# A change to a kernel

A Trainium2 kernel in raw Bass. Each change is traced through the code before it is run; then its result is given, and at the end why.

## The inputs

From the reference program:

~~~python
kernel_name = 'mk_early_fusion_embed_d1_tok_img768_r4_2b1ecd'
~~~

The reference program's inputs, by name, type and shape:

~~~text
x: float32 [64, 3, 224, 224]
x_txt: int32 [64, 32]
L0_tok_ln_gamma: float32 [3840]
L0_tok_ln_beta: float32 [3840]
L0_tok_W: float32 [3840, 192]
L0_tok_b: float32 [192]
L0_txt_tok_table: float32 [50257, 192]
L0_txt_pos_table: float32 [16, 192]
L0_txt_carry_W: float32 [192, 192]
L0_attn_Wqkv_w: float32 [576, 192]
L0_attn_Wqkv_b: float32 [576]
L0_attn_Wproj_w: float32 [192, 192]
L0_attn_Wproj_b: float32 [192]
L0_ffn_w1: float32 [768, 192]
L0_ffn_g1: float32 [192]
L0_ffn_w2: float32 [192, 768]
L0_ffn_g2: float32 [768]
~~~

## The kernel

This version passes the check below. Parts that the changes do not touch are left out, as marked.

~~~python
import itertools
import math
from contextlib import ExitStack
import concourse.bass as bass
from concourse import mybir
F32 = mybir.dt.float32
BF16 = mybir.dt.bfloat16
F16 = mybir.dt.float16
I32 = mybir.dt.int32
ALU = mybir.AluOpType
ACT = mybir.ActivationFunctionType
AX_X = mybir.AxisListType.X
IMAGES, CH, SIDE, PATCH = 64, 3, 224, 16
GRID = SIDE // PATCH
IMG_TOK, TXT_TOK, DIM = GRID * GRID, 32, 192
TOK = IMG_TOK + TXT_TOK
SHIFTS = 5
PATCH_DIM = PATCH * PATCH * SHIFTS * CH
HEADS, HD = 12, 16
HIDDEN = 4 * DIM
BASE = 16
ROWS_A = 8
TA = ROWS_A * GRID
TBI = IMG_TOK - TA
TB = TOK - TA
HALF = DIM // 2
GROUPS, PER = 3, 4
OFFS = PATCH // 2
LO, UP = CH * (PATCH + 2), 64
EDGE = CH * PATCH // OFFS
HI = UP + LO + EDGE
SK = TOK + TB
NCH = HIDDEN // 128
MAGIC16 = 1536.0
MAGIC32 = 12582912.0
NEG = -4.0e10
EPS_LN, EPS_RMS = 1e-5, 1e-6
LIMIT, ROWB, TEXT, V_SETUP = 23, 30, 33, 37
WIDE = HIDDEN + 4
EARLY = 4
RAW_ROWS = 112
N_W = HIDDEN * DIM
MULT = 2 * OFFS
C_F32 = 128 + 128 + MULT + 1
PAIR = 2
STEPS = HEADS // PAIR
Q_SPAN = 32768.0
C_SEL = GROUPS * TB
BLOCKS = 4
C_TRI = C_SEL + BLOCKS * TB
C_MASK = C_TRI + 96 + TB
DENS = GROUPS * TOK
SPREAD = 18
def build(nc, x, x_txt, tok_b, table, g1, g2, shift_w, gam_beta, q_w, carry_t, pos_t, pos_rows, proj_w, w1_t, w2_t,
          cf, cb, out):
    ctx = ExitStack()
    with ctx:
        def sb(name, shape, dt=F32):
            return ctx.enter_context(nc.sbuf_tensor(name, shape, dt))
        def sem(name):
            return ctx.enter_context(nc.semaphore(name))
# ... lines 62 to 72 left out
        low_rows = consts[:, 256 + MULT:C_F32]
        maskc = sb("maskc", [128, C_MASK], BF16)
        sel = maskc[:, 0:C_SEL].rearrange("p (g k) -> p g k", g=GROUPS)
        tri = maskc[:, C_SEL:C_TRI].rearrange("p (b k) -> p b k", b=BLOCKS)
        place = maskc[:, C_TRI:C_MASK]
        nmax = sb("nmax", [128, 2, 128], BF16)
        ident_b = sb("ident_b", [128, 128], BF16)
# ... lines 80 to 93 left out
        wp_pad = sb("wp_pad", [128, GROUPS, DIM])
# ... lines 95 to 105 left out
        den_rows = nc.dram_tensor("den_rows", (PER * SPREAD, DENS // SPREAD), F32, kind="Internal").ap()
        g1_b = sb("g1_b", [128, DIM])
        g2_b = sb("g2_b", [128, HIDDEN])
# ... lines 109 to 112 left out
        idx = sb("idx", [128, IMAGES * TXT_TOK // 128], I32)
# ... lines 114 to 117 left out
        def part(base, lo, n):
            return base[:, lo:lo + n]
        W_ALL = OFFS * DIM
# ... lines 121 to 135 left out
        posr = part(rden_f, 384, DIM)
        cb_f = part(probs[:, :, :, :].rearrange("p a b c -> p (a b c)"), IMAGES * TXT_TOK // 128 * DIM, C_MASK)
        probs_f = probs[:, :, :, :].rearrange("p a b c -> p (a b c)")
        N_G = IMAGES * TXT_TOK // 128
        gath = part(probs_f, 0, N_G * DIM).rearrange("p (g d) -> p g d", d=DIM)
        gel = part(probs_f, 0, 4 * WIDE).rearrange("p (b t d) -> p b t d", b=2, t=2)
        q2 = part(probs_f, 4 * WIDE, HIDDEN).bitcast(F16).rearrange("p (t d) -> p t d", t=2)
# ... lines 143 to 149 left out
        ps = ctx.enter_context(nc.psum_tensor("ps", [128, 8, 512], F32))
# ... lines 151 to 154 left out
        def bank16(b, n, dt):
            return ps[:, b, 0:n // 2].bitcast(dt)
        s_const = sem("constants_loaded")
        s_small = sem("small_weights_loaded")
        s_ffg = sem("projection_and_gains_loaded")
        s_gam = sem("gamma_and_beta_loaded")
        s_wsrc = [sem(f"patch_weights_loaded{i}") for i in range(SHIFTS)]
        s_ffw = sem("ffn_weights_loaded")
        s_abs = sem("ffn_weights_summed")
        s_beta = sem("beta_products_ready")
        s_weff = sem("patch_weights_ready")
        s_idx = sem("token_ids_loaded")
        s_gath = sem("text_rows_gathered")
        s_text = [sem(f"text_rows_placed{i}") for i in range(2)]
        s_late = sem("later_text_rows_ready")
        s_vset = sem("vector_setup_step")
        s_tset = sem("tensor_setup_step")
        s_pad = sem("pixels_cleared")
        s_x = [sem(f"pixels_loaded{i}") for i in range(2)]
        s_side = sem("side_pixels_ready")
        s_pix = sem("even_pixels_regrouped")
        s_odd = sem("odd_pixels_regrouped")
# ... lines 177 to 234 left out
        f_vc = sem("vector_chain_ffn")
        s_apart = {eng: sem(f"waits_apart_{name}") for eng, name in ((nc.vector, "vector"), (nc.gpsimd, "pool"), (nc.scalar, "scalar"))}
        block = ctx.enter_context(nc.Block())
        PAIRS = IMAGES // 2
        XDMA = 5
        ADDS = 3
        MXR = 3
        OCS = 2
        V_FRONT = 5
        SHIFT_ORDER = (0, 3, 4, 1, 2)
        N_SMALL = 5
        S1_ROUNDS = [(0, 0, 3), (1, 0, 2), (1, 2, 3)]
        def after(eng, s, value):
            if not (isinstance(value, int) and value <= 0):
                eng.wait_ge(s, value)
        def apart(eng):
            eng.sem_inc(s_apart[eng], 1)
        def hcols(n, tile):
            return bass.ds(n * (2 * DIM) + tile * DIM, DIM)
        @block.sync
        def _(sp):
            sp.dma_start(consts[:, :], cf).then_inc(s_const, 16)
            sp.dma_start(cb_f, cb).then_inc(s_const, 16)
            with nc.allow_non_contiguous_dma("token ids, once"):
                for k in range(4):
                    sp.dma_start(idx[32 * k:32 * k + 32, :],
                                 x_txt.rearrange("(g k) t -> k t g", k=4)[k]).then_inc(s_idx, 16)
            sp.dma_start(part(o_f, 0, 2 * SHIFTS * OFFS), gam_beta).then_inc(s_gam, 16)
            def load_shift(s):
                sp.dma_start(wraw[s].rearrange("p m d -> p (m d)"), shift_w[s]).then_inc(s_wsrc[s], 16)
            def load_pixels(n, par):
                base = UP * par
                buf = xpix[:, :].rearrange("p (h w) -> p h w", h=GRID)
                rows = x[bass.ds(n, 1)].rearrange("a c (h i) w -> (a c) i h w", i=PATCH)
                for c in range(CH):
                    sp.dma_start(buf[base + PATCH * c:base + PATCH * (c + 1), :, :], rows[c]).then_inc(s_x[par], 16)
                sp.dma_start(buf[base + 48:base + 51, 1:GRID, :],
                             rows[:, PATCH - 1, 0:GRID - 1, :]).then_inc(s_x[par], 16)
                sp.dma_start(buf[base + 51:base + 54, 0:GRID - 1, :],
                             rows[:, 0, 1:GRID, :]).then_inc(s_x[par], 16)
            def place_sides(m, par):
                sp.wait_ge(s_side, m + 1)
                for half, shift in ((0, 1), (1, 0)):
                    row = UP * half + LO
                    sp.dma_start(pix[row:row + EDGE, par, :, shift:IMG_TOK],
                                 side[UP * par:UP * par + CH * PATCH, half, 0:IMG_TOK - shift]).then_inc(s_place, 16)
            load_shift(SHIFT_ORDER[0])
            load_shift(SHIFT_ORDER[1])
            sp.dma_start(wqT[0:RAW_ROWS], q_w).then_inc(s_small, 16)
            sp.dma_start(carryT[0:HALF], carry_t).then_inc(s_small, 16)
            sp.dma_start(posTr[0:HALF], pos_t).then_inc(s_small, 16)
            sp.dma_start(posn, pos_rows).then_inc(s_small, 16)
            sp.dma_start(rowb[0:1, 0:DIM], tok_b.rearrange("(a d) -> a d", a=1)).then_inc(s_small, 16)
            sp.wait_ge(s_pad, 1)
            load_pixels(0, 0)
            for s in SHIFT_ORDER[2:]:
                load_shift(s)
            load_pixels(1, 1)
            sp.dma_start(wp_pad[:, :, :].rearrange("p g d -> p (g d)"), proj_w).then_inc(s_ffg, 16)
            sp.dma_start(g1_b[:, :], g1.partition_broadcast(128)).then_inc(s_ffg, 16)
            sp.dma_start(g2_b[:, :], g2.partition_broadcast(128)).then_inc(s_ffg, 16)
            def place_text(chunk, lo, hi):
                for k in range(4):
                    dst = h_all[TBI:TB, :].rearrange("p (g k t d) -> p g k t d", k=4, t=2, d=DIM)[:, lo:hi, k, 1, :]
                    sp.dma_start(dst, gath[32 * k:32 * k + 32, lo:hi, :]).then_inc(s_text[chunk], 16)
            def next_pixels(m, par):
                sp.wait_ge(s_pix, 2 * (m + 1))
                sp.wait_ge(s_odd, 2 * (m + 1))
                load_pixels(m + 2, par)
            def turn_denominators(n):
                sp.wait_ge(s_oc, OCS * (n + 1))
                sp.dma_start(den[:, :], o_sb[HD:128:32, :, :].rearrange("p g k -> p (g k)")
                             .rearrange("p (s k) -> p s k", s=SPREAD)).then_inc(s_den, 16)
                sp.wait_ge(s_rc, n + 1)
                sp.dma_start(den_rows, den_inv[:, :]).then_inc(s_row, 16)
                sp.wait_ge(s_row, 16 * (n + 1))
                after(sp, s_at, n)
                for j in range(PER):
                    src = den_rows[SPREAD * j:SPREAD * (j + 1), :].rearrange("s k -> (s k)")
                    sp.dma_start(rden[32 * j:32 * j + 32, :, :].rearrange("p g k -> p (g k)"),
                                 src.partition_broadcast(32)).then_inc(s_sh, 16)
            place_sides(0, 0)
            next_pixels(0, 0)
            place_sides(1, 1)
            sp.wait_ge(s_vset, TEXT)
            place_text(0, 0, EARLY)
            place_sides(2, 0)
            next_pixels(1, 1)
            sp.wait_ge(s_late, 1)
            place_text(1, EARLY, N_G)
            place_sides(3, 1)
            next_pixels(2, 0)
            def step_images(n, par, place=True, load=True):
                turn_denominators(n)
                if place:
                    place_sides(n + 4, par)
                if load:
                    next_pixels(n + 3, 1 - par)
# ... lines 333 to 345 left out
            with sp.Fori(0, IMAGES) as n:
                sp.wait_ge(f_y, n + 1)
                for tile, (lo, hi) in enumerate(((0, TA), (TA, TOK))):
                    sp.dma_start(out[bass.ds(n, 1), lo:hi, :].rearrange("a t d -> (a t) d"),
                                 y[0:hi - lo, tile, :]).then_inc(f_out, 16)
            sp.wait_ge(f_out, 32 * IMAGES)
        @block.gpsimd
        def _(pool):
            for clear in (xpix[:, :], side[:, :, :], pix[:, :, :, :]):
                nc.gpsimd.memset(clear, 0.0).then_inc(s_pad, 1)
            pool.wait_ge(s_idx, 64)
            for g in range(N_G):
                nc.gpsimd.indirect_dma_start(out=gath[:, g, :], out_offset=None, in_=table,
                                             in_offset=bass.IndirectOffsetOnAxis(ap=idx[:, g:g + 1], axis=0)
                                             ).then_inc(s_gath, 16)
            def sides(m, par, count):
                pool.wait_ge(s_x[par], 16 * XDMA * count)
                after(pool, s_place, 32 * m)
                rows = slice(UP * par, UP * par + CH * PATCH)
                pixels = xpix[rows, :].rearrange("p (h w) -> p h w", h=GRID)[:, :, PATCH - 1:SIDE - 1]
                apart(pool)
                nc.gpsimd.tensor_copy(side[rows, :, :].rearrange("p s (h w) -> p s h w", h=GRID)[:, :, :, 0:GRID - 1],
                                      pixels.rearrange("p h (w e) -> p e h w", e=PATCH)[:, 0:2]).then_inc(s_side, 1)
                pool.wait_ge(s_side, m + 1)
            def add_squares(m):
                pool.wait_ge(s_sq, m + 1)
                after(pool, s_stat, m)
                for k, (out_, a, b) in enumerate(((xsq[0:HI, 0:4, :], xsq[0:HI, 0:4, :], xsq[0:HI, 4:8, :]),
                                                  (xsq[0:HI, 0:2, :], xsq[0:HI, 0:2, :], xsq[0:HI, 2:4, :]),
                                                  (ssq_sb[0:HI, :], xsq[0:HI, 0, :], xsq[0:HI, 1, :]))):
                    nc.gpsimd.tensor_tensor(out_, a, b, ALU.add).then_inc(s_ssq, 1)
                    pool.wait_ge(s_ssq, ADDS * m + k + 1)
            def patch_roots(m):
                pool.wait_ge(s_fvar, m + 1)
                nc.gpsimd.tensor_tensor(front_st[:, 8:10], front_st[:, 6:8], expo[:, 0:2],
                                        ALU.pow).then_inc(s_frstd, 1)
            def norm_roots(m):
                pool.wait_ge(s_lvar, m + 1)
                nc.gpsimd.tensor_tensor(ln_st[:, 18:20], ln_st[:, 16:18], expo[:, 0:2],
                                        ALU.pow).then_inc(s_lrstd, 1)
            def row_roots(m):
                pool.wait_ge(s_rsq, 2 * m + 2)
                after(pool, s_rms, m)
                apart(pool)
                nc.gpsimd.tensor_scalar(ln_st[:, 32:34], row_ssq[:, :], (1.0 + EPS_RMS) / DIM, EPS_LN * EPS_RMS,
                                        ALU.mult, ALU.add).then_inc(s_var2, 1)
                pool.wait_ge(s_var2, m + 1)
                nc.gpsimd.tensor_tensor(roots[:, bass.ds(m * 4, 2)], ln_st[:, 32:34], expo[:, 0:2],
                                        ALU.pow).then_inc(s_rms, 1)
            zero = pool.to_reg(0.0)
            def clear_later(n, g):
                for e in range(2):
                    pool.wait_ge(s_p, STEPS * n + 2 * g + e + 1)
                    apart(pool)
                    both = probs[0:TB, g, 2 * e:2 * e + 2, 0:2 * TB].rearrange("p j (a k) -> p j a k", a=2)
                    nc.gpsimd.affine_select(both, both, [[0, 2], [0, 2], [1, TB]], ALU.is_ge, zero, base=0,
                                            channel_multiplier=-1).then_inc(s_causal, 1)
            pool.wait_ge(s_pad, 3)
            pool.wait_ge(s_gath, 16 * N_G)
            sides(0, 0, 1)
            sides(1, 1, 1)
            add_squares(0)
            def step_images(n, par, coming, prev=True, old=True, newer=True, newest=True):
                if newer:
                    patch_roots(n + 2)
                if prev:
                    row_roots(n - 2)
                if old:
                    clear_later(n, 0)
                if old:
                    clear_later(n, 1)
                if newer:
                    norm_roots(n + 2)
                if old:
                    clear_later(n, 2)
                if newest:
                    add_squares(n + 3)
                if coming is not None:
                    sides(n + 4, par, coming)
# ... lines 425 to 427 left out
            step_images(1, 1, 3, prev=False)
            with pool.Fori(1, PAIRS - 2) as t:
                for par in range(2):
                    step_images(2 * t + par, par, t + 3)
# ... lines 432 to 436 left out
            def ffn_step(i, b, mid=True):
                if mid:
                    pool.wait_ge(f_ssq, 2 * i)
                    nc.gpsimd.tensor_tensor(roots[:, bass.ds(i * 4 + 6, 2)], gel_sum[:, 1 - b, :], expo[:, 0:2],
                                            ALU.pow).then_inc(f_r1, 1)
                if not (isinstance(i, int) and (i < 0 or i >= IMAGES)):
                    after(pool, f_q2, i - 1)
                    for tile, P in enumerate((TA, TB)):
                        pool.wait_ge(f_g, 2 * i + tile + 1)
                        if tile == 0:
                            if mid:
                                pool.wait_ge(f_r1, i)
                        else:
                            pool.wait_ge(f_v2, 2 * i + 1)
                        for lo in range(0, HIDDEN, HIDDEN // 4):
                            cols = slice(lo, lo + HIDDEN // 4)
                            last = nc.gpsimd.tensor_tensor(v2[0:P, b, tile, cols], gel[0:P, b, tile, cols],
                                                           g2_b[0:P, cols], ALU.mult)
                        last.then_inc(f_v2, 1)
                    pool.wait_ge(f_v2, 2 * i + 2)
            ffn_step(0, 0, mid=False)
            ffn_step(1, 1)
            ffn_step(2, 0)
            ffn_step(3, 1)
            row_roots(IMAGES - 1)
            with pool.Fori(2, PAIRS - 1) as t:
                for b in range(2):
                    ffn_step(2 * t + b, b)
# ... lines 465 to 468 left out
        def _(dve):
            V = nc.vector
            steps = [0]
            def step(ins):
                steps[0] += 1
                ins.then_inc(s_vset, 1)
                dve.wait_ge(s_vset, steps[0])
# ... lines 476 to 480 left out
            step(V.memset(ff_st[:, :, 49:56:2], 1e-5))
            step(V.memset(mean2[:, :], 1.0))
            step(V.memset(row_ssq[:, :], 1.0))
            step(V.memset(roots[:, :], 1.0))
            step(V.memset(gel_sum[:, :, :], 1.0))
            step(V.memset(xnT[HALF:HALF + 1, :, :], 1.0))
            step(V.memset(vaug[:, :, :, :], 1.0))
            step(V.memset(colsum[:, :], 0.0))
            step(V.memset(nmax[:, :, :], 0.0))
            dve.wait_ge(s_const, 32)
            step(V.tensor_copy(maskc[:, :], cb_f))
            step(V.tensor_copy(ident_b[:, :], ident))
            step(V.tensor_copy(ident_h[:, :], ident))
            step(V.tensor_copy(w_eff[:, :, DIM:DIM + 1], mult.unsqueeze(2)))
            step(V.tensor_copy(fold[:, :], consts[:, 128:128 + PER * HD]))
            dve.wait_ge(s_gam, 16)
            def add_shift(s):
                dve.wait_ge(s_wsrc[s], 16)
                for m in range(OFFS):
                    acc = w_eff[0:HI, m, 0:DIM]
                    if s == SHIFT_ORDER[0]:
                        last = V.tensor_scalar(acc, wraw[s][0:HI, m, :], gam_s[0:HI, s, m:m + 1], None, ALU.mult)
                    else:
                        last = V.scalar_tensor_tensor(acc, wraw[s][0:HI, m, :], gam_s[0:HI, s, m:m + 1], acc,
                                                      ALU.mult, ALU.add)
                step(last)
# ... lines 507 to 511 left out
            step(V.tensor_scalar(colsum[0:HALF, 2:3], colsum[0:HALF, 2:3], 14.0, None, ALU.mult))
            assert steps[0] == LIMIT, steps[0]
            dve.wait_ge(s_x[0], 16 * XDMA)
            dve.wait_ge(s_pad, 3)
            V.tensor_copy(pix[UP:UP + LO, 0, :, :],
                          xpix[0:LO, :].rearrange("p (t m e) -> p e m t", m=8, e=2)[:, 1]).then_inc(s_odd, 2)
            dve.wait_ge(s_tset, 1)
            step(V.tensor_scalar(isw[:, 8:9], ps[:, 7, 2:3], 1.0, None, ALU.max))
            step(V.reciprocal(isw[:, 9:10], isw[:, 8:9]))
            step(V.tensor_scalar(isw[:, 6:7], isw[:, 9:10], Q_SPAN, 64.0, ALU.mult, ALU.min))
            for s in SHIFT_ORDER[2:]:
                add_shift(s)
            dve.sem_inc(s_weff, 1)
            dve.wait_ge(s_beta, 1)
            step(V.tensor_tensor(rowb[0:1, 0:DIM], ps[0:1, 5, 256:256 + DIM], rowb[0:1, 0:DIM], ALU.add))
            assert steps[0] == ROWB, steps[0]
            step(V.reciprocal(isw[:, 8:9], isw[:, 6:7]))
            dve.wait_ge(s_tset, 2)
            step(V.tensor_tensor(posr, ps[:, 4, 0:DIM], posn, ALU.add))
            dve.wait_ge(s_gath, 16 * N_G)
            step(V.tensor_tensor(gath[:, 0:EARLY, :], gath[:, 0:EARLY, :],
                                 posr.unsqueeze(1).to_broadcast([128, EARLY, DIM]), ALU.add))
            assert steps[0] == TEXT, steps[0]
            step(V.scalar_tensor_tensor(isw[:, 7:8], isw[:, 8:9], 0.25, isw[:, 8:9], ALU.mult, ALU.mult))
            for c in range(2):
                last = V.tensor_scalar(wq_pad[0:HALF + 1, c].rearrange("p g (j e d) -> p (g j) e d", j=PER, e=2),
                                       wqT[0:HALF + 1, c, :].rearrange("p (h d) -> p h d", d=HD).unsqueeze(2)
                                       .to_broadcast([HALF + 1, HEADS, 2, HD]), isw[0:HALF + 1, 6:7], None, ALU.mult)
            step(last)
# ... lines 541 to 543 left out
            step(V.tensor_copy(bw[:, :], ps[:, 5, 0:DIM]))
            assert steps[0] == V_SETUP, steps[0]
            def ffn_weights():
                dve.wait_ge(s_tset, 5)
                step(V.tensor_scalar(isw[:, 0:2], ps[:, 0, 480:482], 1.0 / N_W, 1e-5, ALU.mult, ALU.max))
                step(V.reciprocal(isw[:, 2:4], isw[:, 0:2]))
                step(V.tensor_scalar(isw[:, 4:6], isw[:, 0:2], 1.0 / 127.0, None, ALU.mult))
                for k in range(2):
                    step(V.tensor_copy(w_step[:, 2 * k:2 * k + 2], isw[:, 4 + k:5 + k].to_broadcast([128, 2])))
            def scale_weights(src, P, n, k):
                step(V.tensor_scalar(wrnd[0:P, 0:n], src, isw[0:P, k:k + 1], 1.0, ALU.mult, ALU.min))
            def round_weights(P, n, dst):
                step(V.tensor_scalar(wrnd[0:P, 0:n], wrnd[0:P, 0:n], -1.0, MAGIC32, ALU.max, ALU.add))
                step(V.tensor_scalar(dst[0:P].rearrange("p k d -> p (k d)"), wrnd[0:P, 0:n], MAGIC32, None,
                                     ALU.subtract))
            def ffn_first_scaled():
                ffn_weights()
                scale_weights(w1n, HALF, 2 * HIDDEN, 2)
            links = [0, None]
            def link(ins):
                links[0] += 1
                ins.then_inc(s_vc, 1)
                dve.wait_ge(s_vc, links[1] + links[0])
# ... lines 567 to 609 left out
            def split_queries(m, b):
                dve.wait_ge(s_q, m + 1)
                V.scalar_tensor_tensor(q_mix[b][:, :, :], q_hi[b][:, :, :], low_rows, ps_q, ALU.mult,
                                       ALU.add).then_inc(s_mix, 1)
                V.tensor_tensor(q_lo[b][:, :, :], ps_q, q_hi[b][:, :, :], ALU.subtract).then_inc(s_lo, 1)
            def maxima(n, r):
                t, g0, g1 = S1_ROUNDS[r]
                k = (TA, TOK)[t]
                if r == 0:
                    after(dve, s_mt, n)
                dve.wait_ge(s_s1, MXR * n + r + 1)
                dst = nmax[0:TB, t, :].rearrange("p (j s) -> p j s", j=PER)[:, :, g0:g1]
                src = ps[0:TB, 4:4 + PER, 0:(g1 - g0) * k].rearrange("p b (g k) -> p b g k", k=k)
                V.tensor_reduce(dst, src, AX_X, ALU.max, negate=True).then_inc(s_mx, 1)
            def invert(n):
                dve.wait_ge(s_den, 16 * (n + 1))
                V.reciprocal(den_inv[:, :], den[:, :]).then_inc(s_rc, 1)
            def normalise(n):
                dve.wait_ge(s_sh, 16 * PER * (n + 1))
                after(dve, s_z, n)
                V.tensor_tensor(aT[:, :, :], o_sb[:, :, :], rden[:, :, :], ALU.mult).then_inc(s_at, 1)
            def regroup_odd(m, par, count):
                dve.wait_ge(s_x[par], 16 * XDMA * count)
                dve.wait_ge(s_sq, m - 1)
                rows = slice(UP * par, UP * par + LO)
                apart(dve)
                V.tensor_copy(pix[UP:UP + LO, par, :, :],
                              xpix[rows, :].rearrange("p (t m e) -> p e m t", m=8, e=2)[:, 1]).then_inc(s_odd, 2)
            def add_attention(n):
                dve.wait_ge(s_z, n + 1)
                for tile, P in enumerate((TA, TB)):
                    rows = h_all[0:P, hcols(n, tile)]
                    last = V.tensor_tensor(rows, ps[0:P, 1, tile * 256:tile * 256 + DIM], rows, ALU.add)
                last.then_inc(s_h2, 1)
            def step_images(n, b, coming, prev=True, old=True, new=True, newer=True, added=None):
                def weigh():
                    if prev:
                        normalise(n - 1)
                def split():
                    if new:
                        split_queries(n + 1, b)
                def add():
                    if prev:
                        add_attention(n - 1)
                if newer:
                    links[:] = [0, (n + 2) * V_FRONT]
                    front(n + 2, weigh, split, add)
                else:
                    weigh()
                    split()
                    add()
                if added is not None:
                    added()
                if new:
                    maxima(n + 1, 0)
                if new:
                    maxima(n + 1, 1)
                if old:
                    invert(n)
                if new:
                    maxima(n + 1, 2)
                if coming is not None:
                    regroup_odd(n + 4, 1 - b, coming)
            dve.wait_ge(s_x[1], 16 * XDMA)
            V.tensor_copy(pix[UP:UP + LO, 1, :, :],
                          xpix[UP:UP + LO, :].rearrange("p (t m e) -> p e m t", m=8, e=2)[:, 1]).then_inc(s_odd, 2)
            dve.wait_ge(s_text[0], 64)
            step_images(-2, 1, 2, prev=False, old=False, new=False)
            V.tensor_tensor(gath[:, EARLY:N_G, :], gath[:, EARLY:N_G, :],
                            posr.unsqueeze(1).to_broadcast([128, N_G - EARLY, DIM]), ALU.add).then_inc(s_late, 1)
            step_images(-1, 0, 2, prev=False, old=False)
            dve.wait_ge(s_text[1], 64)
            step_images(0, 1, 3, prev=False)
            step_images(1, 0, 3)
            with dve.Fori(1, PAIRS - 2) as t:
                for par in range(2):
                    step_images(2 * t + par, 1 - par, t + 3)
            step_images(IMAGES - 4, 1, None)
# ... lines 688 to 693 left out
            F_LINKS = 5
            flinks = [0, None]
            def flink(ins):
                flinks[0] += 1
                ins.then_inc(f_vc, 1)
                dve.wait_ge(f_vc, flinks[1] + flinks[0])
            def copy_rows_turned(m):
                dve.wait_ge(f_t1, m + 1)
                after(dve, f_m1, 2 * m)
                V.tensor_scalar(q1T[0:HALF].rearrange("p t c k -> p (t c k)"), bank16(0, 4 * TB, F16)[0:HALF, :],
                                -MAGIC16, None, ALU.add).then_inc(f_t1s, 1)
            def weigh_steps(i, b):
                after(dve, f_g, 2 * i)
                V.tensor_tensor(ff_st[:, b, 40:44], ff_st[:, b, 28:32], w_step[:, :], ALU.mult).then_inc(f_step, 1)
            def ffn_step(i, b, new=True, mid=True, last_=True, turned=True, steps_=True, between=None, skipped=0):
                m, j, st = i + 1, i - 1, ff_st[:, b, :]
                flinks[:] = [0, (i + 1) * F_LINKS - skipped]
                if new:
                    after(dve, f_q1, m - 1)
                    for tile, P in enumerate((TA, TB)):
                        ins = V.scalar_tensor_tensor(v1[0:P, b, tile, :], h_all[0:P, hcols(m, tile)],
                                                     mean2[0:P, bass.ds(m * 2 + tile, 1)], g1_b[0:P, :],
                                                     ALU.add, ALU.mult)
                    flinks[0] += 1
# ... lines 718 to 787 left out
        def _(act):
            A = nc.scalar.activation
            def regroup_even(m, par, count, tile):
                act.wait_ge(s_x[par], 16 * XDMA * count)
                lo, P = ((0, TA), (TA, TBI))[tile]
                if tile == 0:
                    after(act, s_front, m - 1)
                    after(act, s_sq, m - 1)
                pixels = xpix[UP * par:UP * par + LO, :].rearrange("p (t m e) -> p e m t", m=8, e=2)[:, 0]
                A(pix[0:LO, par, :, lo:lo + P], pixels[:, :, lo:lo + P], ACT.Copy).then_inc(s_pix, 1)
            def edge_squares(m, par):
                act.wait_ge(s_pix, 2 * (m + 1))
                act.wait_ge(s_odd, 2 * (m + 1))
                act.wait_ge(s_place, 32 * (m + 1))
                after(act, s_ssq, ADDS * m)
                for o in (0, OFFS - 1):
                    A(xsq[0:HI, o, :], pix[0:HI, par, o, :], ACT.Square, scale=mult_root[0:HI, o:o + 1])
            def inner_squares(m, par):
                A(xsq[0:HI, 1:OFFS - 1, :], pix[0:HI, par, 1:OFFS - 1, :], ACT.Square,
                  scale=mult_root[0:HI, 1:2]).then_inc(s_sq, 1)
            def exps(n, g):
                act.wait_ge(s_s2, GROUPS * n + g + 1)
                after(act, s_o, GROUPS * n)
                for e in range(2):
                    A(probs[0:TB, g, 2 * e:2 * e + 2, :], ps[0:TB, 4 + 2 * e:6 + 2 * e, 0:SK], ACT.Exp,
                      scale=isw[0:TB, 7:8]).then_inc(s_p, 1)
            def copy_turned(m):
                act.wait_ge(s_xt, m + 1)
                after(act, s_qp, m)
                A(xnT[0:HALF, :, :], ps[0:HALF, 1, 0:2 * TOK].rearrange("p (c k) -> p c k", c=2),
                  ACT.Copy).then_inc(s_xts, 1)
            def copy_attended(n, lo, hi):
                act.wait_ge(s_o, GROUPS * n + hi)
                after(act, s_at, n)
                A(o_sb[:, lo:hi, :], ps_o[:, lo:hi, :], ACT.Copy).then_inc(s_oc, 1)
            def high_queries(m, b):
                act.wait_ge(s_qp, m + 1)
                A(q_hi[b][:, :, :], ps_q, ACT.Copy).then_inc(s_q, 1)
            def copy_values(m):
                act.wait_ge(s_vp, m + 1)
                after(act, s_o, GROUPS * m)
                A(vaug[0:TB, :, :, 0:HD],
                  ps[0:TB, 1, :].rearrange("p (t d) -> p t d", t=2)[:, :, 0:DIM]
                  .rearrange("p t (h d) -> p t h d", d=HD), ACT.Copy, scale=isw[0:TB, 8:9]).then_inc(s_v, 1)
            def copy_maxima(m):
                act.wait_ge(s_mt, m + 1)
                after(act, s_s2, GROUPS * m)
                A(aux[:, :], bank16(1, SK, BF16), ACT.Copy).then_inc(s_aux, 1)
            def row_means(n):
                act.wait_ge(s_h2, n + 1)
                after(act, s_rsq, 2 * n)
                apart(act)
                for tile, P in enumerate((TA, TB)):
                    A(spare[0:P, tile, :], h_all[0:P, hcols(n, tile)], ACT.Copy, scale=-1.0 / DIM,
                      accum_out=mean2[0:P, bass.ds(n * 2 + tile, 1)]).then_inc(s_mean2, 1)
            def row_squares(n):
                after(act, s_var2, n)
                for tile, P in enumerate((TA, TB)):
                    act.wait_ge(s_mean2, 2 * n + tile + 1)
                    apart(act)
                    A(spare[0:P, tile, :], h_all[0:P, hcols(n, tile)], ACT.Square,
                      bias=mean2[0:P, bass.ds(n * 2 + tile, 1)],
                      accum_out=row_ssq[0:P, tile:tile + 1]).then_inc(s_rsq, 1)
            def step_images(n, b, par, coming, prev=True, old=True, new=True, newer=True, newest=True, then=None):
                if old:
                    exps(n, 0)
                if then is not None:
                    then()
                if new:
                    high_queries(n + 1, b)
                if old:
                    exps(n, 1)
                    exps(n, 2)
                if old:
                    copy_attended(n, 0, 2)
                if newest:
                    edge_squares(n + 3, par)
                if prev:
                    row_means(n - 1)
                if old:
                    copy_attended(n, 2, 3)
                if newer:
                    copy_turned(n + 2)
                if newest:
                    inner_squares(n + 3, par)
                if new:
                    copy_values(n + 1)
                if coming is not None:
                    regroup_even(n + 4, 1 - par, coming, 0)
                if prev:
                    row_squares(n - 1)
                if new:
                    copy_maxima(n + 1)
                if coming is not None:
                    regroup_even(n + 4, 1 - par, coming, 1)
            act.wait_ge(s_const, 32)
            act.wait_ge(s_pad, 3)
            for tile in range(2):
                regroup_even(0, 0, 1, tile)
            edge_squares(0, 0)
            inner_squares(0, 0)
            for tile in range(2):
                regroup_even(1, 1, 1, tile)
            act.wait_ge(s_vset, V_SETUP)
            step_images(-2, 1, 1, 2, prev=False, old=False, new=False)
            step_images(-1, 0, 0, 2, prev=False, old=False)
# ... lines 894 to 901 left out
            def weight_sums():
                act.wait_ge(s_ffw, 32)
                act.wait_ge(s_ssq, ADDS * IMAGES)
                A(wrnd[0:HALF, 0:2 * HIDDEN], w1n, ACT.Abs, accum_out=colsum[0:HALF, 0:1]).then_inc(s_abs, 1)
                act.wait_ge(s_abs, 1)
                A(wrnd[:, 0:NCH * DIM], w2n, ACT.Abs, accum_out=colsum[:, 1:2]).then_inc(s_abs, 1)
# ... lines 908 to 912 left out
            def quantise(i, b, tile):
                if tile == 0:
                    act.wait_ge(f_sc, i + 2)
                    after(act, f_t2, i - 1)
                ins = A(q2[0:TB, tile, :], v2[0:TB, 1 - b, tile, :], ACT.Copy, bias=MAGIC16,
                        scale=ff_st[0:TB, b, 38 + tile:39 + tile])
                if tile == 1:
                    ins.then_inc(f_q2, 1)
# ... lines 921 to 959 left out
        def _(pe):
            MM, TR = nc.tensor.matmul, nc.tensor.transpose
            def patches(m, par, first, end):
                if first == 0:
                    pe.wait_ge(s_pix, 2 * (m + 1))
                    pe.wait_ge(s_odd, 2 * (m + 1))
                    pe.wait_ge(s_place, 32 * (m + 1))
                    after(pe, s_tokrd, m)
                for i in range(first, end):
                    tile, o = i // OFFS, i % OFFS
                    lo, P = ((0, TA), (TA, TBI))[tile]
                    last = MM(ps_tok[tile][0:P, :], pix[0:HI, par, o, lo:lo + P], w_eff[0:HI, o, :],
                              start=(o == 0), stop=(o == OFFS - 1))
                if end == 2 * OFFS:
                    last.then_inc(s_front, 1)
            def beta_products(s):
                pe.wait_ge(s_wsrc[s], 16)
                for m in range(OFFS):
                    last = MM(ps[0:1, 5, 256:256 + DIM], beta_s[0:HI, s, m:m + 1], wraw[s][0:HI, m, :],
                              start=(s == SHIFT_ORDER[0] and m == 0), stop=(s == SHIFT_ORDER[-1] and m == OFFS - 1))
                return last
            pe.wait_ge(s_gam, 16)
            beta_products(SHIFT_ORDER[0])
            beta_products(SHIFT_ORDER[1])
            pe.wait_ge(s_vset, LIMIT)
            MM(ps[:, 7, 2:3], ones[:, :], colsum[:, 2:3], start=True, stop=True).then_inc(s_tset, 1)
            for c in range(2):
# ... lines 987 to 990 left out
            last.then_inc(s_beta, 1)
            pe.wait_ge(s_weff, 1)
            for m in range(OFFS):
                last = MM(ps[:, 2, 0:DIM], ones[0:HI, :], w_eff[0:HI, m, 0:DIM], start=(m == 0), stop=(m == OFFS - 1))
            last.then_inc(s_tset, 1)
            pe.wait_ge(s_vset, ROWB)
            MM(ps[:, 5, 0:DIM], ones[0:1, :], rowb[0:1, 0:DIM], start=True, stop=True).then_inc(s_tset, 1)
            patches(0, 0, 0, 2 * OFFS)
            pe.wait_ge(s_vset, V_SETUP)
            pe.wait_ge(s_ffg, 48)
            def square_turn(m):
                pe.wait_ge(s_ssq, ADDS * (m + 1))
                for tile, (lo, P) in enumerate(((0, TA), (TA, TBI))):
                    last = MM(ps_stat[0:P, tile:tile + 1], ssq_sb[0:HI, lo:lo + P], ones[0:HI, 0:1],
                              start=True, stop=True)
                last.then_inc(s_stat, 1)
            def turn(n):
                pe.wait_ge(s_xn, n + 1)
                after(pe, s_h2, n - 2)
                for c in range(2):
                    for tile, P in enumerate((TA, TB)):
                        lo = c * TOK + tile * TA
                        last = TR(ps[0:HALF, 1, lo:lo + P], xn[0:P, tile, c * HALF:(c + 1) * HALF], ident[0:P, 0:P])
                last.then_inc(s_xt, 1)
            def queries(n):
                pe.wait_ge(s_xts, n + 1)
                after(pe, s_oc, OCS * (n - 1))
                for g in range(GROUPS):
                    for c in range(2):
                        K = HALF + 1 - c
                        last = MM(ps_q[:, g, :], wq_pad[0:K, c, g, :],
                                  xnT[0:K, c, :], start=(c == 0), stop=(c == 1))
                last.then_inc(s_qp, 1)
            def token_values(n, b, newer):
                pe.wait_ge(s_mix, n + 1)
                if newer:
                    pe.wait_ge(s_xts, n + 2)
                else:
                    pe.wait_ge(s_h2, n - 1)
                for tile, lo in enumerate((0, TA)):
                    for g in range(GROUPS):
                        at = tile * 256 + g * PER * HD
                        last = MM(ps[0:TB, 1, at:at + PER * HD], q_mix[b][:, g, lo:lo + TB], fold[:, :],
                                  start=True, stop=True)
                last.then_inc(s_vp, 1)
            def score_round(n, b, r):
                t, g0, g1 = S1_ROUNDS[r]
                if r == 0:
                    pe.wait_ge(s_mix, n + 1)
                    after(pe, s_p, STEPS * n)
                else:
                    pe.wait_ge(s_mx, MXR * n + r)
                lo, hi, k, first = (0, TB, TA, 0) if t == 0 else (TA, TOK, TOK, TA)
                out_ = [ps[0:TB, 4 + j, 0:(g1 - g0) * k].rearrange("p (g k) -> p g k", k=k) for j in range(PER)]
                for b_ in range(BLOCKS):
                    lead = 32 * b_
# ... lines 1047 to 1057 left out
            def turn_maxima(n):
                pe.wait_ge(s_mx, MXR * (n + 1))
                pe.wait_ge(s_v, n + 1)
                dst = bank16(1, SK, BF16)
                for lo, P, t in ((0, TB, 1), (TB, TA, 0), (TOK, TB, 1)):
                    last = TR(dst[:, lo:lo + P], nmax[0:P, t, :], ident_b[0:P, 0:P])
                last.then_inc(s_mt, 1)
# ... lines 1065 to 1082 left out
            def values(n, g, new):
                pe.wait_ge(s_causal, STEPS * n + 2 * g + 2)
                if g == 0 and new:
                    pe.wait_ge(s_lo, n + 2)
                for tile, (lo, K, at, end) in enumerate(((0, TA, TB, SK), (TA, TB, 0, TB))):
                    for j in range(PER):
                        last = MM(ps_o[32 * j:32 * j + 32, g, lo:TOK], vaug[0:K, tile, PER * g + j, :],
                                  probs[0:K, g, j, at:end], start=(tile == 0), stop=(tile == 1),
                                  skip_group_check=True)
                last.then_inc(s_o, 1)
            def project(n):
                pe.wait_ge(s_at, n + 1)
                for tile, (lo, P) in enumerate(((0, TA), (TA, TB))):
                    for g in range(GROUPS):
                        last = MM(ps[0:P, 1, tile * 256:tile * 256 + DIM], aT[:, g, lo:lo + P], wp_pad[:, g, :],
                                  start=(g == 0), stop=(g == GROUPS - 1))
                last.then_inc(s_z, 1)
            P1, P2, P3, P4 = 3, 4, 9, 13
            def step_images(n, b, par, count, prev=True, old=True, new=True, newer=True, newest=True, sums=False,
                            late=False):
                def part_of_patches(first, end):
                    if newest:
                        patches(n + 3, par, first, end)
                if old:
                    scores(n, 1 - b, 0)
                if newer:
                    square_turn(n + 2)
                if new:
                    queries(n + 1)
                if old:
                    scores(n, 1 - b, 1)
                if sums:
                    pe.wait_ge(s_abs, 2)
                    pe.wait_ge(s_tokrd, IMAGES)
                    MM(ps[:, 0, 480:482], ones[:, :], colsum[:, 0:2], start=True, stop=True).then_inc(s_tset, 1)
                if prev and not late:
                    project(n - 1)
                if old:
                    scores(n, 1 - b, 2)
                    values(n, 0, new)
                    values(n, 1, new)
                if prev and late:
                    project(n - 1)
                part_of_patches(0, P1)
                if new:
                    score_round(n + 1, b, 0)
                if old:
                    values(n, 2, new)
                if newer:
                    turn(n + 2)
                part_of_patches(P1, P2)
                if new:
                    score_round(n + 1, b, 1)
                    token_values(n + 1, b, newer)
                part_of_patches(P2, P3)
                if new:
                    score_round(n + 1, b, 2)
                part_of_patches(P3, P4)
                if new:
                    turn_maxima(n + 1)
                part_of_patches(P4, 2 * OFFS)
            step_images(-2, 1, 1, 1, prev=False, old=False, new=False)
            step_images(-1, 0, 0, 2, prev=False, old=False)
            step_images(0, 1, 1, 2, prev=False)
            step_images(1, 0, 0, 3)
            with pe.Fori(1, PAIRS - 2) as t:
                for par in range(2):
                    step_images(2 * t + par, 1 - par, 1 - par, t + 2 + par)
            step_images(IMAGES - 4, 1, 1, PAIRS)
            step_images(IMAGES - 3, 0, 0, None, newest=False)
            step_images(IMAGES - 2, 1, 1, None, newer=False, newest=False, sums=True)
            step_images(IMAGES - 1, 0, 0, None, new=False, newer=False, newest=False, late=True)
            def turn_first(n):
                pe.wait_ge(f_q1, n + 1)
                after(pe, f_t1s, n)
                dst = bank16(0, 4 * TB, F16).rearrange("p (t c k) -> p t c k", t=2, c=2)
                for tile in range(2):
                    for c in range(2):
                        last = TR(dst[0:HALF, tile, c, :], q1[0:TB, tile, c * HALF:(c + 1) * HALF],
                                  ident_h[0:TB, 0:TB])
                last.then_inc(f_t1, 1)
            def ffn_first(n):
                pe.wait_ge(f_t1s, n + 1)
                for tile, P in enumerate((TA, TB)):
                    if tile == 0:
                        after(pe, f_g, 2 * n)
                    for half in range(2):
                        for c in range(2):
                            last = MM(ps[0:P, 2 + 2 * tile + half, 0:HIDDEN // 2], q1T[0:HALF, tile, c, 0:P],
                                      w1t[0:HALF, c, half * (HIDDEN // 2):(half + 1) * (HIDDEN // 2)],
                                      start=(c == 0), stop=(c == 1))
                    last.then_inc(f_m1, 1)
            def turn_second(n):
                pe.wait_ge(f_q2, n + 1)
                after(pe, f_t2s, n)
                for tile in range(2):
                    dst = bank16(6 + tile, NCH * TB, F16).rearrange("p (c k) -> p c k", c=NCH)
                    for c in range(NCH):
                        last = TR(dst[:, c, :], q2[0:TB, tile, 128 * c:128 * c + 128], ident_h[0:TB, 0:TB])
                last.then_inc(f_t2, 1)
            def ffn_second(n):
                pe.wait_ge(f_t2s, n + 1)
                after(pe, f_y, n)
                for tile, P in enumerate((TA, TB)):
                    for c in range(NCH):
                        last = MM(ps[0:P, 1, tile * 256:tile * 256 + DIM], q2T[:, tile, c, 0:P], w2t[:, c, :],
                                  start=(c == 0), stop=(c == NCH - 1))
                last.then_inc(f_m2, 1)
            def ffn_step(i, new=True, mid=True, added=None):
                if new:
                    turn_first(i + 1)
                if mid:
                    turn_second(i - 1)
                if new:
                    ffn_first(i + 1)
                if added is not None:
                    pe.wait_ge(s_h2, added)
                if mid:
                    ffn_second(i - 1)
# ... lines 1202 to 1215 left out
def shape_constants():
# ... lines 1217 to 1237 left out
    cb = np.zeros((128, C_MASK), np.float32)
# ... lines 1239 to 1244 left out
    cb[:, C_SEL:C_TRI] = np.tile(ahead.reshape(BLOCKS, 32, TB).transpose(1, 0, 2).reshape(32, BLOCKS * TB), (BLOCKS, 1))
# ... lines 1246 to 1266 left out
    def turned(w, n):
        return w.T.reshape(-1, n, w.shape[0]).transpose(1, 0, 2)
# ... lines 1269 to 1272 left out
    proj_w = np.zeros((PER, 32, GROUPS, DIM), np.float32)
    proj_w[:, 0:HD] = proj.T.reshape(GROUPS, PER, HD, DIM).transpose(1, 2, 0, 3)
    proj_w[0, HD, 0] = given["L0_attn_Wproj_b"]
# ... lines 1276 to 1288 left out
_INS = ['x', 'x_txt', 'L0_tok_b', 'L0_txt_tok_table', 'L0_ffn_g1', 'L0_ffn_g2']
def kernel(**inputs):
# ... lines 1291 to 1295 left out
    for name in _INS:
        a = np.ascontiguousarray(inputs[name])
        arrays["in_" + name] = a
        args.append(nc.dram_tensor("in_" + name, a.shape, mybir.dt.from_np(a.dtype), kind="ExternalInput").ap())
    cf, cb = shape_constants()
    for name, a in [*lay_out(inputs).items(), ("const_f", cf), ("const_b", cb)]:
        arrays[name] = a
        args.append(nc.dram_tensor(name, a.shape, F32, kind="ExternalInput").ap())
    args.append(nc.dram_tensor("out_0", (IMAGES, TOK, DIM), F32, kind="ExternalOutput").ap())
# ... lines 1305 to 1308 left out
~~~

## The check

Each version is built for the chip and then run in the instruction-level simulator with its race detector on. The run must end, and the outputs must be finite and agree with the reference within bounds. A version can fail by a data race, a semaphore race, a deadlock, NaN or inf, wrong values, a read of memory that it has not written, or a refusal by the build. The simulator fills memory that was never written with NaN and refuses most reads of bytes that still belong to an earlier tile.

## Change 1, to the kernel above

~~~diff
--- before.py
+++ after.py
@@ -35,7 +35,7 @@
 MAGIC32 = 12582912.0
 NEG = -4.0e10
 EPS_LN, EPS_RMS = 1e-5, 1e-6
-LIMIT, ROWB, TEXT, V_SETUP = 23, 30, 33, 37
+LIMIT, ROWB, TEXT, V_SETUP = 22, 30, 33, 37
 WIDE = HIDDEN + 4
 EARLY = 4
 RAW_ROWS = 112
@@ -164,7 +164,8 @@
         s_beta = sem("beta_products_ready")
         s_weff = sem("patch_weights_ready")
         s_idx = sem("token_ids_loaded")
-        s_gath = sem("text_rows_gathered")
+        s_gath = [sem(f"text_rows_gathered{i}") for i in range(2)]
+        s_mask = sem("masks_loaded")
         s_text = [sem(f"text_rows_placed{i}") for i in range(2)]
         s_late = sem("later_text_rows_ready")
         s_vset = sem("vector_setup_step")
@@ -254,7 +255,6 @@
         @block.sync
         def _(sp):
             sp.dma_start(consts[:, :], cf).then_inc(s_const, 16)
-            sp.dma_start(cb_f, cb).then_inc(s_const, 16)
             with nc.allow_non_contiguous_dma("token ids, once"):
                 for k in range(4):
                     sp.dma_start(idx[32 * k:32 * k + 32, :],
@@ -289,10 +289,8 @@
             load_pixels(0, 0)
             for s in SHIFT_ORDER[2:]:
                 load_shift(s)
+            sp.dma_start(cb_f, cb).then_inc(s_mask, 16)
             load_pixels(1, 1)
-            sp.dma_start(wp_pad[:, :, :].rearrange("p g d -> p (g d)"), proj_w).then_inc(s_ffg, 16)
-            sp.dma_start(g1_b[:, :], g1.partition_broadcast(128)).then_inc(s_ffg, 16)
-            sp.dma_start(g2_b[:, :], g2.partition_broadcast(128)).then_inc(s_ffg, 16)
             def place_text(chunk, lo, hi):
                 for k in range(4):
                     dst = h_all[TBI:TB, :].rearrange("p (g k t d) -> p g k t d", k=4, t=2, d=DIM)[:, lo:hi, k, 1, :]
@@ -318,6 +316,9 @@
             place_sides(1, 1)
             sp.wait_ge(s_vset, TEXT)
             place_text(0, 0, EARLY)
+            sp.dma_start(wp_pad[:, :, :].rearrange("p g d -> p (g d)"), proj_w).then_inc(s_ffg, 16)
+            sp.dma_start(g1_b[:, :], g1.partition_broadcast(128)).then_inc(s_ffg, 16)
+            sp.dma_start(g2_b[:, :], g2.partition_broadcast(128)).then_inc(s_ffg, 16)
             place_sides(2, 0)
             next_pixels(1, 1)
             sp.wait_ge(s_late, 1)
@@ -354,10 +355,12 @@
             for clear in (xpix[:, :], side[:, :, :], pix[:, :, :, :]):
                 nc.gpsimd.memset(clear, 0.0).then_inc(s_pad, 1)
             pool.wait_ge(s_idx, 64)
-            for g in range(N_G):
-                nc.gpsimd.indirect_dma_start(out=gath[:, g, :], out_offset=None, in_=table,
-                                             in_offset=bass.IndirectOffsetOnAxis(ap=idx[:, g:g + 1], axis=0)
-                                             ).then_inc(s_gath, 16)
+            def gather(lo, hi):
+                for g in range(lo, hi):
+                    nc.gpsimd.indirect_dma_start(out=gath[:, g, :], out_offset=None, in_=table,
+                                                 in_offset=bass.IndirectOffsetOnAxis(ap=idx[:, g:g + 1], axis=0)
+                                                 ).then_inc(s_gath[0 if g < EARLY else 1], 16)
+            gather(0, EARLY)
             def sides(m, par, count):
                 pool.wait_ge(s_x[par], 16 * XDMA * count)
                 after(pool, s_place, 32 * m)
@@ -401,10 +404,14 @@
                     nc.gpsimd.affine_select(both, both, [[0, 2], [0, 2], [1, TB]], ALU.is_ge, zero, base=0,
                                             channel_multiplier=-1).then_inc(s_causal, 1)
             pool.wait_ge(s_pad, 3)
-            pool.wait_ge(s_gath, 16 * N_G)
+            pool.wait_ge(s_gath[0], 16 * EARLY)
             sides(0, 0, 1)
+            gather(EARLY, 2 * EARLY)
+            pool.wait_ge(s_gath[1], 16 * EARLY)
+            add_squares(0)
             sides(1, 1, 1)
-            add_squares(0)
+            gather(2 * EARLY, N_G)
+            pool.wait_ge(s_gath[1], 16 * (N_G - EARLY))
             def step_images(n, par, coming, prev=True, old=True, newer=True, newest=True):
                 if newer:
                     patch_roots(n + 2)
@@ -487,8 +494,7 @@
             step(V.memset(vaug[:, :, :, :], 1.0))
             step(V.memset(colsum[:, :], 0.0))
             step(V.memset(nmax[:, :, :], 0.0))
-            dve.wait_ge(s_const, 32)
-            step(V.tensor_copy(maskc[:, :], cb_f))
+            dve.wait_ge(s_const, 16)
             step(V.tensor_copy(ident_b[:, :], ident))
             step(V.tensor_copy(ident_h[:, :], ident))
             step(V.tensor_copy(w_eff[:, :, DIM:DIM + 1], mult.unsqueeze(2)))
@@ -522,13 +528,15 @@
             for s in SHIFT_ORDER[2:]:
                 add_shift(s)
             dve.sem_inc(s_weff, 1)
+            dve.wait_ge(s_mask, 16)
+            step(V.tensor_copy(maskc[:, :], cb_f))
             dve.wait_ge(s_beta, 1)
             step(V.tensor_tensor(rowb[0:1, 0:DIM], ps[0:1, 5, 256:256 + DIM], rowb[0:1, 0:DIM], ALU.add))
             assert steps[0] == ROWB, steps[0]
             step(V.reciprocal(isw[:, 8:9], isw[:, 6:7]))
             dve.wait_ge(s_tset, 2)
             step(V.tensor_tensor(posr, ps[:, 4, 0:DIM], posn, ALU.add))
-            dve.wait_ge(s_gath, 16 * N_G)
+            dve.wait_ge(s_gath[0], 16 * EARLY)
             step(V.tensor_tensor(gath[:, 0:EARLY, :], gath[:, 0:EARLY, :],
                                  posr.unsqueeze(1).to_broadcast([128, EARLY, DIM]), ALU.add))
             assert steps[0] == TEXT, steps[0]
@@ -675,6 +683,7 @@
                           xpix[UP:UP + LO, :].rearrange("p (t m e) -> p e m t", m=8, e=2)[:, 1]).then_inc(s_odd, 2)
             dve.wait_ge(s_text[0], 64)
             step_images(-2, 1, 2, prev=False, old=False, new=False)
+            dve.wait_ge(s_gath[1], 16 * (N_G - EARLY))
             V.tensor_tensor(gath[:, EARLY:N_G, :], gath[:, EARLY:N_G, :],
                             posr.unsqueeze(1).to_broadcast([128, N_G - EARLY, DIM]), ALU.add).then_inc(s_late, 1)
             step_images(-1, 0, 2, prev=False, old=False)
@@ -880,7 +889,7 @@
                     copy_maxima(n + 1)
                 if coming is not None:
                     regroup_even(n + 4, 1 - par, coming, 1)
-            act.wait_ge(s_const, 32)
+            act.wait_ge(s_const, 16)
             act.wait_ge(s_pad, 3)
             for tile in range(2):
                 regroup_even(0, 0, 1, tile)
@@ -997,7 +1006,6 @@
             MM(ps[:, 5, 0:DIM], ones[0:1, :], rowb[0:1, 0:DIM], start=True, stop=True).then_inc(s_tset, 1)
             patches(0, 0, 0, 2 * OFFS)
             pe.wait_ge(s_vset, V_SETUP)
-            pe.wait_ge(s_ffg, 48)
             def square_turn(m):
                 pe.wait_ge(s_ssq, ADDS * (m + 1))
                 for tile, (lo, P) in enumerate(((0, TA), (TA, TBI))):
@@ -1144,6 +1152,7 @@
             step_images(-2, 1, 1, 1, prev=False, old=False, new=False)
             step_images(-1, 0, 0, 2, prev=False, old=False)
             step_images(0, 1, 1, 2, prev=False)
+            pe.wait_ge(s_ffg, 48)
             step_images(1, 0, 0, 3)
             with pe.Fori(1, PAIRS - 2) as t:
                 for par in range(2):
~~~

### Trace

1. The diff, hunk by hunk.
 - `LIMIT` goes from 23 to 22.
 - `s_gath` becomes a list of two semaphores, and `s_mask` is new.
 - SP: the `cb_f` load leaves `s_const` and is issued after the last `load_shift`, on `s_mask`.
 - SP: the `wp_pad`, `g1_b` and `g2_b` loads (`s_ffg`) move behind `place_text(0, 0, EARLY)`.
 - Pool: the sixteen gathers split 4 + 4 + 8, and `add_squares(0)` now precedes `sides(1, 1, 1)`.
 - DVE: the `maskc` copy moves behind `s_weff`; the `s_const` wait becomes 16; the `s_gath` wait splits, its second half before the late text add.
 - ACT: the `s_const` wait becomes 16.
 - PE: `s_ffg, 48` moves before `step_images(1, ...)`.

2. Step counts. One step leaves the group before `assert steps[0] == LIMIT`, so 23 becomes 22. After it come three `isw` steps (25), three `add_shift` (28), the mask copy (29) and `rowb` (30), equal to `ROWB`. Then reciprocal 31, `posr` 32, gather add 33 = `TEXT`. `V_SETUP` is unaffected. PE's `wait_ge(s_vset, LIMIT)` at 22 still follows the `colsum[0:HALF, 2:3]` scaling, which is step 22. The asserts hold.

3. `s_const` now gets one DMA of 16, and both printed waits ask for 16. Does anything behind them need `cb`? DVE reads `ident`, `mult` and `consts[:, 128:...]`, all in `consts`. ACT's squares read `mult_root`, whose definition is left out. The width `C_F32 = 128 + 128 + MULT + 1` with `MULT = 2 * OFFS` has room for `mult` and a second set of eight columns, and ACT's printed code reads no `cb_f`. No printed waiter still asks for 32.

4. Who owns the bytes of `cb_f` meanwhile? N_G = 64*32/128 = 16, so `gath` is columns 0..3072 of `probs_f` and `cb_f` starts at 3072. TA = 112, TB = 116, C_MASK = 3*116 + 4*116 + 96 + 116 = 1024, so it ends at 4096; `probs` holds 3*4*344 = 4128 columns. The DMA and the gathers are disjoint. The next writers of those columns are the `exps` of image 0, behind PE work that follows `V_SETUP` (37), after the copy at step 29. That region is free of conflict.

5. Can `maskc` be read before step 29? Its views `sel`, `tri`, `place` are for attention scores; the bodies of `scores` and `score_round` are partly left out, but both are called only from `step_images`, after PE's `wait_ge(s_vset, V_SETUP)`. The copy itself waits `s_mask, 16`, the full increment of the single DMA; the Trainium skill says only the full 16 means that all data landed. `maskc` is therefore written first.

6. Does the `s_mask` wait stall a cycle? SP reaches the load after `wait_ge(s_pad, 1)` and loads without waits. `s_pad` comes from Pool's first memset, which needs nothing. PE gives `s_beta` before it waits for `s_weff`, and `s_weff` is incremented before the wait, so PE goes on. No cycle forms here.

7. Gather counts. Group 0 has g = 0..3: 64 on `s_gath[0]`; Pool and DVE wait 16*4 = 64. Group 1: g = 4..7 give 64, Pool waits 64, then g = 8..15 bring 192; Pool and DVE wait 16*12 = 192. Could the 64 be filled by a later gather? Those are issued only after Pool passes the 64. Every wait means complete transfers, and `idx` was complete at `s_idx, 64` earlier.

8. Data of `gath`. Step 33 touches columns 0..3 of the group axis after `s_gath[0]` reached 64. While it runs, gathers may write groups 4..15, disjoint columns. The late add on `EARLY:N_G` follows DVE's own new wait for 192, and `s_late` then releases `place_text(1, ...)`. That DMA against `exps(0)` overwriting `probs`: DVE's `s_text[1]` wait stands before its step 0, but it does not hold `exps(0)`, which runs on ACT. ACT's lines between step -1 and its setup of later steps are left out, so its own ordering is not judged. The diff leaves the order of `s_late` and `place_text(1)` as it was.

9. Pool's reorder as a possible deadlock. `add_squares(0)` waits `s_sq, 1`. ACT gives it after `edge_squares(0, 0)`, needing `s_pix` 2 (ACT's own), `s_odd` 2 and `s_place` 32. `s_odd` is DVE's copy after `LIMIT`, needing `s_x[0]` and `s_pad`. `s_place` 32 is `place_sides(0, 0)`, needing `s_side` 1, from `sides(0, 0, 1)`, earlier on Pool. SP's later `place_sides(1, 1)` waits `s_side` 2, but nothing that `s_sq` 1 needs lies behind it on SP. After `add_squares(0)`, `sides(1, 1, 1)` needs `s_x[1]` 80, loaded by SP without a vector wait. Everything proceeds.

10. Further on SP: `wait_ge(s_vset, TEXT)` needs step 33, hence `s_gath[0]` (Pool's first four) and `s_tset` 2 from PE, which precedes `patches(0)`. Then the `s_ffg` loads have no waits. `place_sides(2, 0)` needs `s_side` 3, from Pool's `step_images(-2, ...)`, after the last gathers. Those depend on SP only through `s_x[1]`, already issued. DVE's `front(0)` body is left out; `patch_roots(0)` now follows the last gathers, whose completion needs no DVE action. The chain ends.

11. Same-engine neighbours on Pool. `sides(0)` follows the three memsets, with `wait_ge(s_pad, 3)` between. `add_squares(0)` has semaphore waits after each add. `sides(1)` writes rows 64..111 of `side`, cleared before and waited. `xsq` comes from ACT under `s_sq`. Nothing newly adjacent lacks a wait, as the Trainium skill demands across Q7 cores.

12. Late `wp_pad`, `g1_b`, `g2_b`. The first `project` is n - 1 = 0 in `step_images(1, ...)`, since step 0 has `prev=False`; PE's wait for 48 stands right before it, and three DMAs give exactly 48. `g1_b` in DVE's FFN comes after `add_attention`, which waits `s_z` from PE's projection. `g2_b` on Pool follows `row_roots`, whose `s_rsq` traces through ACT, `s_h2`, DVE and `s_z`. So all three readers inherit the 48. One DVE setup step is left out between `wq_pad` and `bw`; no printed line there reads these buffers.

13. Forecast: no fault is found in printed lines. The riskiest new access is the late text add on `gath[:, EARLY:N_G, :]`, closed by `dve.wait_ge(s_gath[1], 16 * (N_G - EARLY))`; next is the deferred mask copy, closed by `s_mask` and `V_SETUP`. Remaining doubt sits in the omitted lines. The version is expected to pass.

Verdict before the run: it passes the check (chance of passing: 89 in 100).

### Result

The version passed the check. It also gave the right result on a Trainium2 chip.

## Why change 1 passed

A near version failed with a data race:

~~~text
RaceCondition: Serialization hazard (Pool instruction with Q7 core 4 reading SBUF partitions 64-79 then Pool instruction with Q7 core 0 reading SBUF partitions 64-79): the earlier instruction completes at semaphore $114 >= 64 and engine Pool has only waited for $114 >= 0 when the current instruction issues; two Q7 cores both reading, or both writing, the same 16 SBUF partitions at the same time can corrupt data and hang the Pool engine (seen on trn2 hardware). Make the Pool engine wait for the earlier instruction's completion before it issues the current one.
Earlier instruction:
[cut]
~~~

From that version to this one:

~~~diff
--- before.py
+++ after.py
@@ -405,10 +405,11 @@
                                             channel_multiplier=-1).then_inc(s_causal, 1)
             pool.wait_ge(s_pad, 3)
+            pool.wait_ge(s_gath[0], 16 * EARLY)
             sides(0, 0, 1)
             gather(EARLY, 2 * EARLY)
+            pool.wait_ge(s_gath[1], 16 * EARLY)
             add_squares(0)
             sides(1, 1, 1)
             gather(2 * EARLY, N_G)
-            pool.wait_ge(s_gath[0], 16 * EARLY)
             pool.wait_ge(s_gath[1], 16 * (N_G - EARLY))
             def step_images(n, par, coming, prev=True, old=True, newer=True, newest=True):
@@ -1006,5 +1007,4 @@
             patches(0, 0, 0, 2 * OFFS)
             pe.wait_ge(s_vset, V_SETUP)
-            pe.wait_ge(s_ffg, 48)
             def square_turn(m):
                 pe.wait_ge(s_ssq, ADDS * (m + 1))
@@ -1153,4 +1153,5 @@
             step_images(-1, 0, 0, 2, prev=False, old=False)
             step_images(0, 1, 1, 2, prev=False)
+            pe.wait_ge(s_ffg, 48)
             step_images(1, 0, 0, 3)
             with pe.Fori(1, PAIRS - 2) as t:
~~~

The weakest place is `sides(1, 1, 1)` on Pool. Its operand `xpix[rows, :]` has `rows = slice(UP * par, ...)`, so it starts at partition 64 and core 0 serves partitions 64-79. Each gather reads its indices from `idx[:, g:g + 1]`, starting at partition 0, so core 4 serves those same partitions. `apart(pool)` only increments a semaphore; it waits for no gather.

The deciding rule comes from the message: Pool must wait for the earlier instruction's completion before two cores both read, or both write, the same 16 partitions. The skill page supports the base of it: successive Pool instructions are no barrier between cores.

The near version had no gather wait before `sides(1, 1, 1)`; both stood after `gather(2 * EARLY, N_G)`. The message says Pool had waited only for `$114 >= 0` where 64 was due. Before `sides(1, 1, 1)` only the gathers among Pool's instructions bring a semaphore to 64, and 64 is the fourth gather of a group, so the earlier instruction is the gather of g = 3 or g = 7; the text is cut and `$114` is not named, so which of the two stays open.

Here `pool.wait_ge(s_gath[0], 16 * EARLY)` and `pool.wait_ge(s_gath[1], 16 * EARLY)` both precede `sides(1, 1, 1)`, covering both candidates. The next eight gathers follow the closing `pool.wait_ge(s_side, m + 1)` inside `sides`, and the 192 wait covers them before `step_images`. The original kernel waited for all sixteen gathers before any `sides`.

The trace in hindsight. The forecast was right. Step 10 is false in two details. The last gathers stand behind `sides(1, 1, 1)`, which waits `after(pool, s_place, 32 * m)`, and behind `add_squares(0)`, which waits `s_sq`. They therefore depend on SP also through `place_sides(0, 0)`, and on DVE through `s_odd`, not only on `s_x[1]`. Both come earlier on their engines, as step 9 shows, so its conclusion that the chain ends still holds. Recounted: 22, 30, 33 and 37 for the steps, 1024 and 4128 columns, 64 and 192 for the gathers.

Step 7 found the waits that decide the case but used them only for transfer counts. Step 11 looked at Pool's neighbours without setting the `idx` reads from partition 0 against the partition-64 start of `sides(1, 1, 1)`, so the real risk was not named.

The pass settles in the simulator the doubts over `scores`, `score_round`, ACT's omitted lines in step 8 and `front` in step 10. Step 3 inferred the place of `mult_root` from a width, and step 12 passed over an unseen setup step; the run shows no fault in either.

To carry over. When gathers are interleaved with Pool compute, compare the start partitions of the Pool instructions, adjacent or not, reads included, and find a completion wait or an explicit drain between any two in which different cores both read, or both write, the same 16 partitions.
